# A change to a kernel

A Trainium2 kernel in raw Bass. Each change is traced through the code before it is run; then its result is given, and at the end why.

## The inputs

The reference program's inputs, by name, type and shape:

~~~text
x: float32 [2, 2048, 512]
ctx_1024: float32 [2, 77, 512]
L0_xattn_sa_wq: float32 [512, 512]
L0_xattn_sa_wk: float32 [512, 512]
L0_xattn_sa_wv: float32 [512, 512]
L0_xattn_sa_wo: float32 [512, 512]
L0_xattn_ca_wq: float32 [512, 512]
L0_xattn_ca_wk: float32 [512, 512]
L0_xattn_ca_wv: float32 [512, 512]
L0_xattn_ca_wo: float32 [512, 512]
L0_xattn_g_sa: float32 [512]
L0_xattn_b_sa: float32 [512]
L0_xattn_g_qca: float32 [512]
L0_xattn_b_qca: float32 [512]
L0_xattn_g_kca: float32 [512]
L0_xattn_b_kca: float32 [512]
L0_xattn_g_vca: float32 [512]
L0_xattn_b_vca: float32 [512]
L0_xattn_g_out: float32 [512]
L0_xattn_b_out: float32 [512]
L0_xattn_ffn_w1: float32 [2048, 512]
L0_xattn_ffn_b1: float32 [2048]
L0_xattn_ffn_w2: float32 [512, 2048]
L0_xattn_ffn_b2: float32 [512]
L1_xattn_W_qkv: float32 [1536, 512]
L1_xattn_b_qkv: float32 [1536]
L1_xattn_W_o: float32 [512, 512]
L1_xattn_b_o: float32 [512]
L1_xattn_ln_gamma: float32 [512]
L1_xattn_ln_beta: float32 [512]
~~~

## The kernel

This version passes the check below. Parts that the changes do not touch are left out, as marked.

~~~python
from contextlib import ExitStack
import concourse.bass as bass
from concourse import mybir
F32 = mybir.dt.float32
F32R = mybir.dt.float32r
ALU = mybir.AluOpType
ACT = mybir.ActivationFunctionType
AX = mybir.AxisListType
P = 128
BATCH, SEQ, D = 2, 2048, 512
CTX = 77
HEADS, DH = 16, 32
DFF = 4 * D
KC = D // P
GROUP = P // DH
CHUNK = 512
TILES = CHUNK // P
CHUNKS = SEQ // CHUNK
KT = SEQ // P
BANKS = 8
EPS = 1e-5
SCALE = float(DH) ** -0.5
STREAMS = range(BATCH)
class Tally:
    def __init__(self, sem, per, credit=False, ahead=0):
        self.sem, self.per, self.start = sem, per, per if credit else ahead
        self.given = per - ahead if credit else 0
    def at(self, it, k):
        return it * self.per + (k + self.start)
class Chain:
    def __init__(self, eng, tally, it):
        self.eng, self.tally, self.it, self.n = eng, tally, it, 0
    def link(self, ins):
        self.n += 1
        return ins.then_inc(self.tally.sem, 1)
    def settle(self, alone=None):
        value = self.tally.at(self.it, self.n)
        if alone:
            alone.wait(self.eng, self.tally.sem, value)
        else:
            self.eng.wait_ge(self.tally.sem, value)
    def end(self):
        assert self.n == self.tally.per, (self.n, self.tally.per)
class Alone:
    def __init__(self, sem):
        self.sem = sem
    def wait(self, eng, sem, value):
        eng.wait_ge(sem, value)
        eng.sem_inc(self.sem, 1)
class Ring:
# ... lines 51 to 55 left out
    def bank(self, e):
        return e % self.banks
    def free(self, it, e):
        back = e - self.banks
        r = self.readers[back]
        n = self.readers[:back % len(self.readers)].count(r) + 1 - (self.tallies[r].per if back < 0 else 0)
        return self.tallies[r].sem, self.tallies[r].at(it, n)
def split_product(pe, out, pairs):
    n = len(pairs)
    for i, ((ah, al), (bh, bl)) in enumerate(pairs):
        pe.matmul(out, ah, bh, start=(i == 0), stop=False)
        pe.matmul(out, ah, bl, start=False, stop=False)
        last = pe.matmul(out, al, bh, start=False, stop=(i == n - 1))
    return last
def transposes(pe, bank, src, kc, ident):
    for t in range(TILES):
        last = pe.transpose(bank[:, t * P:(t + 1) * P], src[:, t, kc * P:(kc + 1) * P], ident)
    return last
LN_STEPS = 3 * TILES
def make_constants(nc, ctx):
    ident = ctx.enter_context(nc.sbuf_tensor("ident", [P, P], F32))
    ones = ctx.enter_context(nc.sbuf_tensor("ones", [P, DH], F32))
    minus_half = ctx.enter_context(nc.sbuf_tensor("minus_half", [P, TILES], F32))
    made = ctx.enter_context(nc.semaphore("constants_made"))
    with nc.Block() as block:
        @block.gpsimd
        def _(pool):
            pool.memset(ones[:], 1.0).then_inc(made, 1)
            pool.memset(minus_half[:], -0.5).then_inc(made, 1)
            pool.memset(ident[:], 0.0).then_inc(made, 1)
            pool.wait_ge(made, 3)
            pool.affine_select(out=ident[:], in_=ident[:], compare_op=ALU.not_equal, fill=1.0, base=0,
                               pattern=[[-1, P]], channel_multiplier=1).then_inc(made, 1)
            pool.wait_ge(made, 4)
    sp_alone = Alone(ctx.enter_context(nc.semaphore("sync_waits")))
    dve_alone = Alone(ctx.enter_context(nc.semaphore("vector_waits")))
    return ident, ones, minus_half, sp_alone, dve_alone
def split_weights(nc, name, jobs, raw):
    with ExitStack() as ctx:
        loaded = [ctx.enter_context(nc.semaphore(f"{name}_w_loaded{i}")) for i in range(2)]
        hi_made = ctx.enter_context(nc.semaphore(f"{name}_w_hi"))
        lo_made = ctx.enter_context(nc.semaphore(f"{name}_w_lo"))
        block = ctx.enter_context(nc.Block())
        @block.sync
        def _(sp):
            for n, (src, hi, lo) in enumerate(jobs):
                if n >= 2:
                    sp.wait_ge(lo_made, n - 1)
                sp.dma_start(raw[n % 2][:], src).then_inc(loaded[n % 2], 16)
        @block.scalar
        def _(act):
            for n, (src, hi, lo) in enumerate(jobs):
                act.wait_ge(loaded[n % 2], 16 * (n // 2 + 1))
                act.activation(hi, raw[n % 2][:], ACT.Copy).then_inc(hi_made, 1)
        @block.vector
        def _(dve):
            for n, (src, hi, lo) in enumerate(jobs):
                dve.wait_ge(hi_made, n + 1)
                dve.tensor_tensor(lo, raw[n % 2][:], hi.bitcast(F32), ALU.subtract).then_inc(lo_made, 1)
            dve.wait_ge(lo_made, len(jobs))
def rows_of(a, t=TILES):
    return a.rearrange("(t p) n -> p t n", p=P)
def load_broadcast(eng, dst, src, sem):
    return eng.dma_start(dst, src.rearrange("(a n) -> a n", a=1).to_broadcast(list(dst.shape))).then_inc(sem, 16)
def project_qkv(nc, const, x, wq, wk, wv, gain_d, bias_d, scratch):
    ident, ones, minus_half, sp_alone, dve_alone = const
    xn_d, q_hi_d, q_lo_d, k_hi_d, k_lo_d, v_d = scratch
# ... lines 123 to 130 stand in the diff
        xn = [sb(f"xn{s}", [P, TILES, D]) for s in STREAMS]
        xT = [[sb(f"xT{p}{s}", [P, KC, CHUNK], F32R) for p in ("hi", "lo")] for s in STREAMS]
        stage = [{n: [sb(f"{n}T{p}{s}", [P, KC, CHUNK], F32R) for p in ("hi", "lo")] for n in "qk"} for s in STREAMS]
        vst = [sb(f"v{s}", [P, TILES, D]) for s in STREAMS]
# ... lines 135 to 272 stand in the diff
def self_attention(nc, const, scratch, oT_d):
    ident, ones, minus_half, sp_alone, dve_alone = const
    xn_d, q_hi_d, q_lo_d, k_hi_d, k_lo_d, v_d = scratch
    STACK = 3 * DH
    ROWS = STACK + 2
    STEPS = BATCH * CHUNKS
    GROUPS = HEADS // GROUP
    QBUF, PBUF = 4, 4
    UNITS = TILES * GROUP * CHUNKS
    ALL_UNITS = UNITS + 1
    UB, SB = 3, 3
    UNIT_BANKS, SCORE_BANKS, O_BANK, L_BANK = 0, UB, UB + SB, UB + SB + 1
    DIRECT = (2, 5, 8, 11, 14)
    ADDED = [kt for kt in range(KT) if kt not in DIRECT]
    ADDS = len(ADDED) - 1
    NO_UNITS, TURN_AT = 2, 12
    SLOTS = [4 * (kt != NO_UNITS) + (kt - 1 in DIRECT) for kt in range(KT)]
    EARLY = ALL_UNITS - sum(SLOTS[:TURN_AT + 1])
    assert sum(SLOTS) == ALL_UNITS
    SUMS_AT = sum(SLOTS[:NO_UNITS]) - 1
    with ExitStack() as ctx:
        def sb(name, shape, dt=F32):
            return ctx.enter_context(nc.sbuf_tensor("b_" + name, shape, dt))
        def tally(name, per, credit=False):
            return Tally(ctx.enter_context(nc.semaphore("b_" + name)), per, credit)
        kst = [sb(f"k_stack{b}", [ROWS, GROUP, SEQ], F32R) for b in STREAMS]
        qst = [sb(f"q_stack{i}", [ROWS, GROUP, CHUNK], F32R) for i in range(QBUF)]
        vt = [sb(f"v{b}", [P, KT, P]) for b in STREAMS]
        probs = [sb(f"probs{i}", [P, GROUP, CHUNK]) for i in range(PBUF)]
        part_max = [sb(f"part_max{i}", [P, TILES * GROUP, CHUNKS]) for i in range(2)]
        neg_max = [sb(f"neg_max{i}", [P, TILES * GROUP]) for i in range(2)]
        row_hi = [sb(f"row_hi{i}", [GROUP, CHUNK], F32R) for i in range(2)]
        row_lo = [sb(f"row_lo{i}", [GROUP, CHUNK], F32R) for i in range(2)]
        added = [sb(f"added{i}", [P, GROUP, CHUNK]) for i in range(2)]
        o_sb = [sb(f"o{i}", [P, CHUNK]) for i in range(2)]
        inv = [sb(f"inv{i}", [P, CHUNK]) for i in range(2)]
        psum = ctx.enter_context(nc.psum_tensor("b_psum", [P, BANKS, 512], F32))
        k_loaded = [tally(f"k_loaded{b}", 64) for b in STREAMS]
        q_loaded = [tally(f"q_loaded{i}", 48 * STEPS // QBUF) for i in range(QBUF)]
        rows_loaded = [tally(f"rows_loaded{i}", 32 * STEPS // QBUF) for i in range(QBUF)]
# ... lines 313 to 326 left out
        ones_made = ctx.enter_context(nc.semaphore("b_ones_made"))
# ... lines 328 to 333 left out
        def same_bank_before(n):
            per = STEPS * ALL_UNITS
# ... lines 336 to 338 left out
        def _(pool):
            for b in STREAMS:
                pool.memset(kst[b][STACK:ROWS].bitcast(F32), 1.0).then_inc(ones_made, 1)
            pool.sem_inc(adds.sem, adds.given)
            def body(it):
                for q in range(STEPS):
                    for i, kt in enumerate(ADDED):
                        if i == 0:
                            continue
                        n, total = q * KT + kt, added[q % 2][:]
                        pool.wait_ge(exped.sem, exped.at(it, GROUP * (n + 1)))
                        if i == 1:
                            pool.wait_ge(l_done.sem, l_done.at(it, q - 1))
                            before = probs[(q * KT + ADDED[0]) % PBUF][:]
                        else:
                            pool.wait_ge(adds.sem, adds.at(it, q * ADDS + i - 1))
                            before = total
                        pool.tensor_tensor(total, before, probs[n % PBUF][:], ALU.add).then_inc(adds.sem, 1)
# ... lines 357 to 360 left out
        def _(sp):
            sp.sem_inc(pv_done.sem, pv_done.per)
            sp.sem_inc(l_done.sem, l_done.per)
            for i in range(2):
                sp.sem_inc(o_stored[i].sem, o_stored[i].per)
# ... lines 366 to 376 left out
            def send_rows(it, q):
                sp_alone.wait(sp, rows_made.sem, rows_made.at(it, q + 1))
# ... lines 379 to 381 left out
            def store_o(it, q):
                sp_alone.wait(sp, o_made.sem, o_made.at(it, q + 1))
                sp.dma_start(oT_d[bass.ds(it * P, P), tokens(q):tokens(q) + CHUNK], o_sb[q % 2][:]).then_inc(
                    o_stored[q % 2].sem, 16)
            def body(it, last):
                for q in range(STEPS):
                    if q == 0:
                        sp_alone.wait(sp, pv_done.sem, pv_done.at(it, 0))
                        load_k(it, 1)
                    if q == CHUNKS and not last:
                        sp_alone.wait(sp, pv_done.sem, pv_done.at(it, CHUNKS * KT))
                        load_k(it + 1, 0)
                    if q + 2 < STEPS or not last:
                        sp_alone.wait(sp, pv_done.sem, pv_done.at(it, (q - 1) * KT))
                        load_q(*((it, q + 2) if q + 2 < STEPS else (it + 1, q + 2 - STEPS)))
                    if q >= 1:
                        store_o(it, q - 1)
                    if q + 1 < STEPS:
                        send_rows(it, q + 1)
                    elif not last:
                        send_rows(it + 1, 0)
                store_o(it, STEPS - 1)
# ... lines 404 to 413 left out
        def _(pe):
# ... lines 415 to 433 left out
            def body(it, last_group):
                pending = None
                for q in range(STEPS):
                    todo = iter(units_of(q, last_group))
                    def units(n):
                        for _ in range(n):
                            step, u = next(todo, (0, None))
# ... lines 441 to 493 left out
        def _(act):
# ... lines 495 to 500 left out
            def body(it):
                for q in range(STEPS):
                    for kt in range(KT):
                        n = q * KT + kt
                        act.wait_ge(pv_done.sem, pv_done.at(it, n - PBUF + 1))
                        if (kt - PBUF) % KT in ADDED:
                            step, which = (q if kt >= PBUF else q - 1), ADDED.index((kt - PBUF) % KT)
                            act.wait_ge(adds.sem, adds.at(it, step * ADDS + max(which, 1)))
                        for h in range(GROUP):
                            act.wait_ge(scored.sem, scored.at(it, GROUP * n + h + 1))
                            act.activation(probs[n % PBUF][:, h, :], psum[:, SCORE_BANKS + (GROUP * n + h) % SB, :],
                                           ACT.Exp, scale=SCALE).then_inc(exped.sem, 1)
                        if kt == 0 and q >= 1:
                            copy_o(it, q - 1)
                copy_o(it, STEPS - 1)
# ... lines 516 to 519 left out
        def _(dve):
# ... lines 521 to 548 left out
            def body(it, last):
                for q in range(STEPS):
                    todo = units_of(q, last)
                    for step, u in todo[:SUMS_AT]:
                        unit(it, step, u)
                    if q >= 1:
                        finish_o(it, q - 1)
                    for step, u in todo[SUMS_AT:]:
                        unit(it, step, u)
                finish_o(it, STEPS - 1)
# ... lines 559 to 563 left out
def context_keys(nc, const, name, ctx_d, wk_d, wv_d, norms, biases, kblk, values):
    ident, ones, minus_half, sp_alone, dve_alone = const
    with ExitStack() as ctx:
        def sb(n, shape, dt=F32):
            return ctx.enter_context(nc.sbuf_tensor(f"{name}_{n}", shape, dt))
        def sem(n):
            return ctx.enter_context(nc.semaphore(f"{name}_{n}"))
        rows = sb("ctx", [CTX, BATCH, D])
        w = [sb("wk", [P, KC, D]), sb("wv", [P, KC, D])]
        xT = [sb("kin_T", [P, KC, BATCH * CTX]), sb("vin_T", [P, KC, BATCH * CTX])]
# ... lines 574 to 577 left out
        stats, mv = sb("stats", [CTX, BATCH, 6]), sb("mv", [CTX, BATCH, 2])
        veps, rstd = sb("veps", [CTX, BATCH]), sb("rstd", [CTX, BATCH])
        psum = ctx.enter_context(nc.psum_tensor(f"{name}_psum", [P, BANKS, 512], F32))
        loaded, zeroed, veps_made, rstd_made = sem("loaded"), sem("zeroed"), sem("veps_made"), sem("rstd_made")
        steps, normed, filled, emptied = sem("vector_steps"), sem("normed"), sem("filled"), sem("emptied")
# ... lines 583 to 585 left out
        def _(sp):
            sp.dma_start(rows[:], ctx_d.rearrange("(b n) d -> n b d", b=BATCH)).then_inc(loaded, 16)
            for i, d in enumerate((wk_d, wv_d)):
                sp.dma_start(w[i][:], d.rearrange("(c p) n -> p c n", p=P)).then_inc(loaded, 16)
# ... lines 590 to 593 left out
            if biases:
                sp.dma_start(kbias[:], biases[0]).then_inc(loaded, 16)
                load_broadcast(sp, vbias[:], biases[1], loaded)
        @block.gpsimd
        def _(pool):
            pool.memset(kblk[:], 0.0).then_inc(zeroed, 1)
            if norms:
                pool.wait_ge(veps_made, 1)
                pool.tensor_tensor(rstd[:], veps[:], minus_half[0:CTX, 0:BATCH], ALU.pow).then_inc(rstd_made, 1)
        @block.vector
        def _(dve):
            chain = Chain(dve, Tally(steps, 0), 0)
            dve.wait_ge(loaded, 16 * LOADS)
            if norms:
# ... lines 608 to 613 left out
                dve.tensor_scalar(veps[:], mv[:, :, 1], EPS, None, ALU.add).then_inc(veps_made, 1)
# ... lines 615 to 619 left out
                dve.wait_ge(rstd_made, 1)
                for i in range(2):
                    for b in range(BATCH):
                        dve.scalar_tensor_tensor(y[i][:, b, :], y[i][:, b, :], rstd[:, b:b + 1], gb[i][1][:],
                                                 ALU.mult, ALU.add).then_inc(normed, 1)
            for i in range(2):
                for c in range(KC):
                    dve.wait_ge(filled, i * KC + c + 1)
                    dve.tensor_copy(xT[i][:, c, :], psum[:, i * KC + c, 0:BATCH * CTX]).then_inc(emptied, 1)
            dve.wait_ge(zeroed, 1)
            for c in range(KC):
                dve.wait_ge(filled, 2 * KC + c + 1)
                for h in range(GROUP):
                    r = slice(h * DH, (h + 1) * DH)
                    out = kblk[r, :, c, h * CTX:(h + 1) * CTX]
                    src = psum[r, c, 0:BATCH * CTX].rearrange("p (b n) -> p b n", b=BATCH)
                    if biases:
                        dve.tensor_scalar(out, src, kbias[r, c:c + 1], None, ALU.add).then_inc(emptied, 1)
                    else:
                        dve.tensor_copy(out, src).then_inc(emptied, 1)
            for b in range(BATCH):
                dve.wait_ge(filled, 3 * KC + b + 1)
                src = psum[0:CTX, KC + b, :]
                if biases:
                    dve.tensor_tensor(values[:, b, :], src, vbias[:], ALU.add).then_inc(emptied, 1)
                else:
                    dve.tensor_copy(values[:, b, :], src).then_inc(emptied, 1)
            dve.wait_ge(emptied, 2 * KC + KC * GROUP + BATCH)
        @block.tensor
        def _(pe):
            pe.wait_ge(loaded, 16 * LOADS)
            if norms:
                pe.wait_ge(normed, 2 * BATCH)
            for i in range(2):
                for c in range(KC):
# ... lines 655 to 657 left out
                    last.then_inc(filled, 1)
            pe.wait_ge(emptied, 2 * KC)
            for c in range(KC):
                for k in range(KC):
                    last = pe.matmul(psum[:, c, 0:BATCH * CTX], w[0][:, k, c * P:(c + 1) * P], xT[0][:, k, :],
                                     start=(k == 0), stop=(k == KC - 1))
                last.then_inc(filled, 1)
            for b in range(BATCH):
                for k in range(KC):
                    last = pe.matmul(psum[0:CTX, KC + b, :], xT[1][:, k, b * CTX:(b + 1) * CTX], w[1][:, k, :],
                                     start=(k == 0), stop=(k == KC - 1))
                last.then_inc(filled, 1)
def attention_order(first):
    tiles = BATCH * TILES
    places = {}
    def put(slot, place, steps):
        places.setdefault((slot, place), []).extend(steps)
    def steps(kind, ahead, s, which):
        return [(kind, ahead, s, j) for j in which]
    def projected(ahead, s, t):
        return [("out0", ahead, s, t)] + ([("n2", ahead, s, t - 1)] if t else []) + [("n1", ahead, s, t)]
    if first:
        put(4, 0, [("split", 1, 0, 0)])
        put(5, 0, projected(1, 0, 0))
        put(5, 1, projected(1, 0, 1))
        put(6, 0, projected(1, 0, 2))
        put(6, 1, projected(1, 0, 3) + [("split", 1, 1, 0), ("n2", 1, 0, 3)])
        put(7, 0, steps("turn", 1, 0, (0, 1)))
        put(7, 1, steps("turn", 1, 0, (2, 3)))
        put(8, 0, steps("q", 1, 0, (0, 1)))
        put(8, 1, steps("q", 1, 0, (2, 3)))
        put(9, 0, projected(1, 1, 0))
        put(9, 1, projected(1, 1, 1))
        put(10, 0, projected(1, 1, 2))
        put(10, 1, projected(1, 1, 3) + [("n2", 1, 1, 3)])
        put(0, 0, steps("turn", 0, 1, range(KC)))
        put(1, 0, steps("q", 0, 1, (0,)))
        put(2, 0, steps("q", 0, 1, (1,)))
        put(3, 0, steps("q", 0, 1, (2,)))
        put(3, 1, steps("q", 0, 1, (3,)))
    else:
        for ahead, s, turn, q in ((0, 1, 10, (0, 0, 1, 2)), (1, 0, 4, (5, 6, 8, 9))):
# ... lines 700 to 706 stand in the diff
            return [(kind, tile, g) for g in groups] if 0 <= tile < tiles else []
        if not first and i in (2, 2 + TILES):
            order.append(("residual", (i - 2) // TILES, 0))
        order += at("soft", i - 1) + at("scores", i) + ([] if first else at("n2", i - 4))
        order += at("pT", i - 2, (0, 1)) + at("out", i - 3) + at("pT", i - 2, (2,)) + places.get((i, 0), [])
        order += at("pT", i - 2, (3,)) + at("exp", i) + places.get((i, 1), []) + at("pv", i - 2)
    return order
def cross_attention(nc, const, name, first, x_d, out_d, oT_d, wo0_d, wq_d, wo_d, vectors, q_bias_d, kblk, values):
    ident, ones, minus_half, sp_alone, dve_alone = const
    GW = GROUP * CTX
    N = BATCH * TILES
    with ExitStack() as ctx:
        def sb(n, shape, dt=F32):
            return ctx.enter_context(nc.sbuf_tensor(f"{name}_{n}", shape, dt))
        def tally(n, per, credit=False):
            return Tally(ctx.enter_context(nc.semaphore(f"{name}_{n}")), per, credit)
        weights = ([("wo0", wo0_d)] if first else []) + [("wq", wq_d), ("wo", wo_d)]
        w = {n: (sb(n + "_hi", [P, KC, D], F32R), sb(n + "_lo", [P, KC, D], F32R)) for n, _ in weights}
        vec = [sb(f"vec{i}", [P, D]) for i in range(len(vectors))]
        q_bias = None if first else sb("q_bias", [P, KC])
        oT = sb("oT", [P, KC, CHUNK]) if first else None
        xin = sb("xin", [P, TILES, D]) if first else None
        x = [sb(f"x{s}", [P, TILES, D]) for s in STREAMS]
        xT = [[sb(f"xT{p}{s}", [P, KC, CHUNK], F32R) for p in ("hi", "lo")] for s in STREAMS]
        qT = [sb(f"qT{s}", [P, KC, CHUNK]) for s in STREAMS]
        probs = [sb(f"probs{i}", [P, HEADS, CTX]) for i in range(3)]
        pT = sb("pT", [CTX, HEADS, P])
        o2T = [[sb(f"o2T{p}{i}", [P, KC, P], F32R) for p in ("hi", "lo")] for i in range(2)]
        y = [sb(f"y{s}", [P, TILES, D]) for s in STREAMS]
        row_max = sb("row_max", [P, HEADS])
        row_sum, row_inv = ([sb(f"{n}{i}", [P, HEADS]) for i in range(2)] for n in ("row_sum", "row_inv"))
        stats, mv = sb("stats", [P, TILES, 6]), sb("mv", [P, TILES, 2])
        veps, rstd = sb("veps", [P, TILES]), sb("rstd", [P, TILES])
        psum = ctx.enter_context(nc.psum_tensor(f"{name}_psum", [P, BANKS, 512], F32))
        RING = 2
        PREP_BANKS, ATT_BANKS, S_BANK = 0, RING, 2 * RING
        split_weights(nc, name, [(d.rearrange("(c p) n -> p c n", p=P), w[n][0][:], w[n][1][:]) for n, d in weights], qT)
        order = attention_order(first)
        prep = [(kind, s, j) for s in STREAMS for kind in (("out0",) if first else ()) + ("turn", "q")
                for j in range(4)]
# ... lines 747 to 754 left out
        def was_read(it, e):
            events, readers, read = (prep, prep_readers, prep_read) if e in prep else (att, att_readers, att_read)
# ... lines 757 to 766 left out
        veps_made, rstd_made, normed = tally("veps_made", N), tally("rstd_made", N), tally("normed", N)
# ... lines 768 to 771 left out
        stored = [tally(f"stored{s}", 16, True) for s in STREAMS]
        params = ctx.enter_context(nc.semaphore(f"{name}_params"))
# ... lines 774 to 787 left out
        def run(eng, prepare, attend):
            for kind, _, s, j in start:
                prepare(0, kind, s, j)
            def body(it, last):
                for e in order:
                    if is_prep(e):
                        kind, ahead, s, j = e
                        if not (last and ahead):
                            prepare(it + 1 if ahead else it, kind, s, j)
                    else:
                        attend(it, *e)
# ... lines 799 to 802 left out
        def _(sp):
            for s in STREAMS:
                sp.sem_inc(stored[s].sem, stored[s].per)
            for v, d in zip(vec, vectors):
                load_broadcast(sp, v[:], d, params)
            if not first:
                sp.dma_start(q_bias[:], q_bias_d).then_inc(params, 16)
            def tokens(it, s):
                return bass.ds(it * CHUNK + s * SEQ, CHUNK)
            def load_oT(it, s, wait=True):
                if wait:
                    sp_alone.wait(sp, oT_lo.sem, oT_lo.at(it, s))
                sp.dma_start(oT[:], oT_d[:, tokens(it, s)].rearrange("(c p) n -> p c n", p=P)).then_inc(oT_loaded.sem, 16)
            def load_xin(it, s, wait=True):
                if wait:
                    sp_alone.wait(sp, *was_read(it - 1 + s, ("out0", 1 - s, TILES - 1)))
                sp.dma_start(xin[:], rows_of(x_d[tokens(it, s), :])).then_inc(xin_loaded.sem, 16)
            def load_x(it, s, wait=True):
                if wait:
                    sp_alone.wait(sp, *was_read(it - 1, ("turn", s, KC - 1)))
                sp.dma_start(x[s][:], rows_of(x_d[tokens(it, s), :])).then_inc(x_loaded[s].sem, 16)
            def load_y(it, s):
                sp_alone.wait(sp, stored[s].sem, stored[s].at(it, 0))
# ... lines 826 to 832 left out
            def body(it, last):
                if first and not last:
                    load_oT(it + 1, 0)
                    load_xin(it + 1, 0)
                    load_oT(it + 1, 1)
                if not first and not last:
                    load_x(it + 1, 0)
                    load_x(it + 1, 1)
                store(it, 0)
                if not last:
                    load_xin(it + 1, 1) if first else load_y(it + 1, 0)
                store(it, 1)
                if not first and not last:
                    load_y(it + 1, 1)
# ... lines 847 to 861 left out
        def _(pool):
            def inverse_root(it, n, t):
                pool.wait_ge(veps_made.sem, veps_made.at(it, n + 1))
                pool.tensor_tensor(rstd[:, t:t + 1], veps[:, t:t + 1], minus_half[:, 0:1], ALU.pow).then_inc(
                    rstd_made.sem, 1)
# ... lines 867 to 885 left out
        def _(pe):
# ... lines 887 to 912 left out
            def attend(it, kind, i, g):
# ... lines 914 to 939 left out
                else:
                    pe.wait_ge(*was_read(it, ("pv", i, 0)))
                    hi, lo = o2T[i % 2]
# ... lines 943 to 947 left out
        def _(act):
# ... lines 949 to 984 left out
        def _(dve):
# ... lines 986 to 1027 left out
            def attend(it, kind, i, g):
# ... lines 1029 to 1046 left out
                elif kind == "pv":
                    n = att.index((kind, i, g))
                    dve.wait_ge(pv_hi.sem, pv_hi.at(it, i + 1))
                    hi, lo = (a[:].rearrange("p c n -> p (c n)") for a in o2T[i % 2])
# ... lines 1051 to 1070 left out
def mlp(nc, const, x_d, out_d, w1_d, w2_d, b1_d, b2_d, gain_d, bias_d):
    ident, ones, minus_half, sp_alone, dve_alone = const
    PART = 2
    PARTS = DFF // P // PART
    RING, ACC = 4, 4
    SLOTS = range(2)
    N = BATCH * CHUNKS // 2
    with ExitStack() as ctx:
        def sb(n, shape, dt=F32):
            return ctx.enter_context(nc.sbuf_tensor(f"m_{n}", shape, dt))
        def tally(n, per, credit=False, ahead=0):
            return Tally(ctx.enter_context(nc.semaphore(f"m_{n}")), per, credit, ahead)
        w1 = [sb(f"w1_{p}", [P, KC, DFF], F32R) for p in ("hi", "lo")]
        w2 = [sb(f"w2_{p}", [P, DFF // P, D], F32R) for p in ("hi", "lo")]
        gain, bias, b2 = sb("gain", [P, D]), sb("bias", [P, D]), sb("b2", [P, D])
# ... lines 1086 to 1088 left out
        hT = [sb(f"hT_{p}", [P, KC, CHUNK], F32R) for p in ("hi", "lo")]
        relu = [sb(f"relu{i}", [P, CHUNK]) for i in range(2)]
        hidden = [[sb(f"hidden_{p}{i}", [P, PART, CHUNK], F32R) for p in ("hi", "lo")] for i in range(2)]
        stats, mv = sb("stats", [P, TILES, 6]), sb("mv", [P, TILES, 2])
        veps, rstd = sb("veps", [P, TILES]), sb("rstd", [P, TILES])
        psum = ctx.enter_context(nc.psum_tensor("m_psum", [P, BANKS, 512], F32))
        jobs = [(w1_d[k * P:(k + 1) * P, :], w1[0][:, k, :], w1[1][:, k, :]) for k in range(KC)]
        raw = [x[0][:].rearrange("p t n -> p (t n)"), x[1][:].rearrange("p t n -> p (t n)")]
        split_weights(nc, "m1", jobs, raw)
        jobs = [(w2_d[k * 4 * P:(k + 1) * 4 * P, :].rearrange("(c p) n -> p c n", p=P),
                 w2[0][:, 4 * k:4 * k + 4, :], w2[1][:, 4 * k:4 * k + 4, :]) for k in range(KC)]
        split_weights(nc, "m2", jobs, x)
        MADE = PARTS * PART
        EVENTS = MADE + KC
        d_emptied = tally("vector_emptied", 2 * KC, True, KC)
        a_emptied = tally("scalar_emptied", 2 * MADE, True)
        ring = Ring(RING, ("A" * MADE + "D" * KC) * 2, {"D": d_emptied, "A": a_emptied})
        filled = tally("filled", 2 * EVENTS, ahead=KC)
        hi_made = tally("hT_hi_made", 2 * KC, ahead=KC)
        hidden_made = tally("hidden_made", 2 * MADE, True)
        split = tally("hidden_hi_made", 2 * MADE)
        part_used = tally("part_used", 2 * PARTS, True)
        out_emptied = tally("out_emptied", 2 * TILES, True)
        loaded = [tally(f"loaded{s}", 16) for s in SLOTS]
        stored = [tally(f"stored{s}", 16, True) for s in SLOTS]
        steps = tally("vector_steps", 2 * LN_STEPS, ahead=LN_STEPS)
        veps_made, rstd_made = tally("veps_made", 2, ahead=1), tally("rstd_made", 2, ahead=1)
# ... lines 1116 to 1118 left out
        params = ctx.enter_context(nc.semaphore("m_params"))
        block = ctx.enter_context(nc.Block())
        def event(s, j):
            return s * EVENTS + j
# ... lines 1123 to 1133 left out
            def body(it, last):
                for s in SLOTS:
                    if s == 0:
                        load(it, 1)
                    elif not last:
                        load(it + 1, 0)
                    sp_alone.wait(sp, out_emptied.sem, out_emptied.at(it, (s + 1) * TILES))
                    sp.dma_start(rows_of(out_d[bass.ds(it * (2 * CHUNK) + s * CHUNK, CHUNK), :]), x[s][:]).then_inc(
                        stored[s].sem, 16)
# ... lines 1143 to 1151 left out
            def norm(it, s, k):
                pool.wait_ge(veps_made.sem, veps_made.at(it, k))
                pool.tensor_tensor(rstd[:], veps[:], minus_half[:], ALU.pow).then_inc(rstd_made.sem, 1)
                pool.wait_ge(x_read.sem, x_read.at(it, k))
                pool.tensor_tensor(x[s][:], x[s][:], b2[:].unsqueeze(1).to_broadcast([P, TILES, D]),
                                   ALU.add).then_inc(b2_added.sem, 1)
# ... lines 1158 to 1192 left out
            def body(it, last):
                for s in SLOTS:
                    pe.wait_ge(d_emptied.sem, d_emptied.at(it, s * KC))
                    up(it, s, 0)
                    for part in range(1, PARTS):
                        up(it, s, part)
                        down(it, s, part - 1)
                    if s == 0 or not last:
                        turn(it, s, event(s, MADE))
                    down(it, s, PARTS - 1)
# ... lines 1203 to 1214 left out
            def body(it, last):
                for s in SLOTS:
                    for j in range(MADE):
                        e, n = event(s, j), s * MADE + j
                        act.wait_ge(filled.sem, filled.at(it, e + 1))
                        act.wait_ge(hidden_made.sem, hidden_made.at(it, n - 1))
                        act.activation(relu[j % 2][:], psum[:, ring.bank(e), :], ACT.Relu,
                                       bias=b1[:, j:j + 1]).then_inc(a_emptied.sem, 1)
                    if s == 0 or not last:
                        turn(it, s, event(s, MADE))
# ... lines 1225 to 1233 left out
            def norm(it, s, k, chain):
                x_ = x[s]
                dve.wait_ge(loaded[s].sem, loaded[s].at(it + 1 if k == 2 else it, 16))
                for t in range(TILES):
                    chain.link(dve.bn_stats(stats[:, t, :], x_[:, t, :]))
                chain.settle(dve_alone)
                for t in range(TILES):
                    chain.link(dve.bn_aggr(mv[:, t, :], stats[:, t, :]))
                chain.settle()
                dve.tensor_scalar(veps[:], mv[:, :, 1], EPS, None, ALU.add).then_inc(veps_made.sem, 1)
                for t in range(TILES):
                    last = chain.link(dve.scalar_tensor_tensor(h[:, t, :], x_[:, t, :], mv[:, t, 0:1], gain[:],
                                                               ALU.subtract, ALU.mult))
                chain.settle()
                dve.sem_inc(x_read.sem, 1)
                dve.wait_ge(rstd_made.sem, rstd_made.at(it, k))
                for t in range(TILES):
                    last = dve.scalar_tensor_tensor(h[:, t, :], h[:, t, :], rstd[:, t:t + 1], bias[:],
                                                    ALU.mult, ALU.add)
                last.then_inc(h_made.sem, 1)
# ... lines 1254 to 1289 left out
        xn, v = dram("xn_scratch", [tokens, D]), dram("v_scratch", [tokens, D])
# ... lines 1291 to 1345 left out
~~~

## The check

Each version is built for the chip and then run in the instruction-level simulator with its race detector on. The run must end, and the outputs must be finite and agree with the reference within bounds. A version can fail by a data race, a semaphore race, a deadlock, NaN or inf, wrong values, a read of memory that it has not written, or a refusal by the build. The simulator fills memory that was never written with NaN and refuses most reads of bytes that still belong to an earlier tile. The race detector takes semaphore waits and drains, with what follows from them, as order. Queue order serves between TensorE's matmuls and transposes, except in the row-tile case below; on another engine it does not order a compute instruction's write after an earlier compute instruction's read, whatever the distance. It also counts as data races, when nothing orders them, two engines on one PSUM bank and 32-partition quadrant, reads included; two matmuls from different row tiles of one tiling mode into one bank and quadrant; and two Pool instructions in which different Q7 cores both read or both write the same 16 partitions, the cores being counted from each operand's start partition. A wait on an engine's compute instruction covers its earlier compute instructions. Most reads of SBUF or PSUM bytes last written under another tensor's name are refused, padding included.

## Change 1, to the kernel above

~~~diff
--- before.py
+++ after.py
@@ -123,8 +123,8 @@
     with ExitStack() as ctx:
         def sb(name, shape, dt=F32):
             return ctx.enter_context(nc.sbuf_tensor("a_" + name, shape, dt))
-        def tally(name, per, credit=False):
-            return Tally(ctx.enter_context(nc.semaphore("a_" + name)), per, credit)
+        def tally(name, per, credit=False, ahead=0):
+            return Tally(ctx.enter_context(nc.semaphore("a_" + name)), per, credit, ahead)
         w = {n: (sb(f"w{n}_hi", [P, KC, D], F32R), sb(f"w{n}_lo", [P, KC, D], F32R)) for n in "qkv"}
         gain, bias = sb("gain", [P, D]), sb("bias", [P, D])
         xin = [sb(f"xin{s}", [P, TILES, D]) for s in STREAMS]
@@ -135,138 +135,191 @@
         stats, mv = sb("stats", [P, TILES, 6]), sb("mv", [P, TILES, 2])
         veps, rstd = sb("veps", [P, TILES]), sb("rstd", [P, TILES])
         psum = ctx.enter_context(nc.psum_tensor("a_psum", [P, BANKS, 512], F32))
-        raw = [xin[0][:].rearrange("p t n -> p (t n)"), xin[1][:].rearrange("p t n -> p (t n)")]
-        jobs = []
-        for n, src in (("q", wq), ("k", wk), ("v", wv)):
-            jobs.append((src.rearrange("(c p) n -> p c n", p=P),
-                         w[n][0][:], w[n][1][:]))
-        split_weights(nc, "a", jobs, xin)
+        raws = (stage[1]["q"][0], stage[1]["k"][0], stage[1]["k"][1])
+        jobs = [(src.rearrange("(c p) n -> p c n", p=P), raw[:].bitcast(F32), w[n][0][:], w[n][1][:])
+                for n, src, raw in zip("qkv", (wq, wk, wv), raws)]
         PER_STREAM = 4 * 4
         params = ctx.enter_context(nc.semaphore("a_params"))
+        w_loaded, w_hi, w_lo = (ctx.enter_context(nc.semaphore("a_w_" + n)) for n in ("loaded", "hi", "lo"))
         loaded = [tally(f"x_loaded{s}", 16) for s in STREAMS]
         normed = [tally(f"normed{s}", 1, True) for s in STREAMS]
-        filled = tally("bank_filled", 2 * PER_STREAM)
-        hi_made = tally("hi_made", 2 * 12)
-        emptied = tally("bank_emptied", 2 * PER_STREAM, True)
-        steps = tally("vector_steps", 2 * LN_STEPS)
-        veps_made = tally("veps_made", 2)
-        rstd_made = tally("rstd_made", 2)
+        filled = tally("bank_filled", 2 * PER_STREAM, ahead=KC)
+        hi_made = tally("hi_made", 2 * 12, ahead=KC)
+        emptied = tally("bank_emptied", 2 * PER_STREAM, True, ahead=KC)
+        steps = tally("vector_steps", 2 * LN_STEPS, ahead=LN_STEPS)
+        veps_made = tally("veps_made", 2, ahead=1)
+        rstd_made = tally("rstd_made", 2, ahead=1)
         stored = [{n: tally(f"{n}_stored{s}", 16 * (2 if n in "qk" else 1), True) for n in ("xn", "q", "k", "v")}
                   for s in STREAMS]
         ring = Ring(BANKS, "D" * (2 * PER_STREAM), {"D": emptied})
         block = ctx.enter_context(nc.Block())
-        def event(s, j):
-            return s * PER_STREAM + j
+        def events(s, last):
+            kinds = ("q", "k", "v") if last and s == 1 else ("q", "k", "turn", "v")
+            return [(kind, 1 - s if kind == "turn" else s, c, s * PER_STREAM + 4 * n + c, s * 12 + 4 * n + c)
+                    for n, kind in enumerate(kinds) for c in range(4)]
+        first_turn = [("turn", 0, c, c - KC, c - KC) for c in range(KC)]
+        def iterations(eng, body):
+            with eng.Fori(0, CHUNKS - 1) as it:
+                body(it, False)
+            body(CHUNKS - 1, True)
         @block.scalar
         def _(act):
+            def load_x(it, s):
+                act.wait_ge(normed[s].sem, normed[s].at(it, 0))
+                act.dma_start(xin[s][:], rows_of(x[bass.ds(it * CHUNK + s * SEQ, CHUNK), :])).then_inc(loaded[s].sem, 16)
+            def split(n):
+                src, raw, hi, lo = jobs[n]
+                act.wait_ge(w_loaded, 16 * (n + 1))
+                act.activation(hi, raw, ACT.Copy).then_inc(w_hi, 1)
+            def step(it, kind, s, c, e, n):
+                if kind == "v":
+                    return
+                hi = xT[s][0] if kind == "turn" else stage[s][kind][0]
+                if kind in "qk" and c == 0:
+                    act.wait_ge(stored[s][kind].sem, stored[s][kind].at(it, 0))
+                act.wait_ge(filled.sem, filled.at(it, e + 1))
+                act.activation(hi[:, c, :], psum[:, ring.bank(e), :], ACT.Copy).then_inc(hi_made.sem, 1)
+            def body(it, last):
+                for s in STREAMS:
+                    if not last:
+                        load_x(it + 1, s)
+                    for event in events(s, last):
+                        step(it, *event)
+            for s in STREAMS:
+                act.sem_inc(normed[s].sem, normed[s].per)
+                load_x(0, s)
             load_broadcast(act, gain[:], gain_d, params)
             load_broadcast(act, bias[:], bias_d, params)
-            for s in STREAMS:
-                act.sem_inc(normed[s].sem, normed[s].per)
-            with act.Fori(0, CHUNKS) as it:
-                for s in STREAMS:
-                    act.wait_ge(normed[s].sem, normed[s].at(it, 0))
-                    act.dma_start(xin[s][:], rows_of(x[bass.ds(it * CHUNK + s * SEQ, CHUNK), :])).then_inc(loaded[s].sem, 16)
-                for s in STREAMS:
-                    for j in range(12):
-                        e = event(s, j)
-                        part, c = divmod(j, 4)
-                        hi = (xT[s][0], stage[s]["q"][0], stage[s]["k"][0])[part]
-                        if part and c == 0:
-                            st = stored[s]["qk"[part - 1]]
-                            act.wait_ge(st.sem, st.at(it, 0))
-                        act.wait_ge(filled.sem, filled.at(it, e + 1))
-                        act.activation(hi[:, c, :], psum[:, ring.bank(e), :], ACT.Copy).then_inc(hi_made.sem, 1)
+            split(0)
+            split(1)
+            for event in first_turn:
+                step(0, *event)
+            split(2)
+            act.wait_ge(w_lo, len(jobs))
+            iterations(act, body)
         @block.gpsimd
         def _(pool):
-            with pool.Fori(0, CHUNKS) as it:
-                for s in STREAMS:
-                    pool.wait_ge(veps_made.sem, veps_made.at(it, s + 1))
-                    pool.tensor_tensor(rstd[:], veps[:], minus_half[:], ALU.pow).then_inc(rstd_made.sem, 1)
+            def inverse_root(it, n):
+                pool.wait_ge(veps_made.sem, veps_made.at(it, n))
+                pool.tensor_tensor(rstd[:], veps[:], minus_half[:], ALU.pow).then_inc(rstd_made.sem, 1)
+            def body(it, last):
+                inverse_root(it, 1)
+                if not last:
+                    inverse_root(it, 2)
+            inverse_root(0, 0)
+            iterations(pool, body)
         @block.vector
         def _(dve):
-            dve.sem_inc(emptied.sem, emptied.per)
-            dve.wait_ge(params, 32)
-            with dve.Fori(0, CHUNKS) as it:
+            def norm(chain, it, s, n):
+                dve.wait_ge(loaded[s].sem, loaded[s].at(it, 16))
+                dve.wait_ge(stored[s]["xn"].sem, stored[s]["xn"].at(it, 0))
+                x_, y_ = xin[s], xn[s]
+                for t in range(TILES):
+                    chain.link(dve.bn_stats(stats[:, t, :], x_[:, t, :]))
+                chain.settle(dve_alone)
+                for t in range(TILES):
+                    chain.link(dve.bn_aggr(mv[:, t, :], stats[:, t, :]))
+                chain.settle()
+                dve.tensor_scalar(veps[:], mv[:, :, 1], EPS, None, ALU.add).then_inc(veps_made.sem, 1)
+                for t in range(TILES):
+                    chain.link(dve.scalar_tensor_tensor(y_[:, t, :], x_[:, t, :], mv[:, t, 0:1], gain[:],
+                                                        ALU.subtract, ALU.mult))
+                chain.settle()
+                dve.wait_ge(rstd_made.sem, rstd_made.at(chain.it, n))
+                for t in range(TILES):
+                    last = dve.scalar_tensor_tensor(y_[:, t, :], y_[:, t, :], rstd[:, t:t + 1], bias[:],
+                                                    ALU.mult, ALU.add)
+                last.then_inc(normed[s].sem, 1)
+            def split(n):
+                src, raw, hi, lo = jobs[n]
+                dve.wait_ge(w_hi, n + 1)
+                dve.tensor_tensor(lo, raw, hi.bitcast(F32), ALU.subtract).then_inc(w_lo, 1)
+            def step(it, kind, s, c, e, n):
+                bank = psum[:, ring.bank(e), :]
+                if kind == "v":
+                    if c == 0:
+                        dve.wait_ge(stored[s]["v"].sem, stored[s]["v"].at(it, 0))
+                    dve.wait_ge(filled.sem, filled.at(it, e + 1))
+                    dve.tensor_copy(vst[s][:, c, :], bank).then_inc(emptied.sem, 1)
+                    return
+                hi, lo = xT[s] if kind == "turn" else stage[s][kind]
+                if kind in "qk" and c == 0:
+                    dve.wait_ge(stored[s][kind].sem, stored[s][kind].at(it, 0))
+                dve.wait_ge(hi_made.sem, hi_made.at(it, n + 1))
+                dve.tensor_tensor(lo[:, c, :], bank, hi[:, c, :].bitcast(F32), ALU.subtract).then_inc(emptied.sem, 1)
+            def body(it, last):
                 chain = Chain(dve, steps, it)
                 for s in STREAMS:
-                    dve.wait_ge(loaded[s].sem, loaded[s].at(it, 16))
-                    dve.wait_ge(stored[s]["xn"].sem, stored[s]["xn"].at(it, 0))
-                    x_, y_ = xin[s], xn[s]
-                    for t in range(TILES):
-                        chain.link(dve.bn_stats(stats[:, t, :], x_[:, t, :]))
-                    chain.settle(dve_alone)
-                    for t in range(TILES):
-                        chain.link(dve.bn_aggr(mv[:, t, :], stats[:, t, :]))
-                    chain.settle()
-                    dve.tensor_scalar(veps[:], mv[:, :, 1], EPS, None, ALU.add).then_inc(veps_made.sem, 1)
-                    for t in range(TILES):
-                        chain.link(dve.scalar_tensor_tensor(y_[:, t, :], x_[:, t, :], mv[:, t, 0:1], gain[:],
-                                                            ALU.subtract, ALU.mult))
-                    chain.settle()
-                    dve.wait_ge(rstd_made.sem, rstd_made.at(it, s + 1))
-                    for t in range(TILES):
-                        last = dve.scalar_tensor_tensor(y_[:, t, :], y_[:, t, :], rstd[:, t:t + 1], bias[:],
-                                                        ALU.mult, ALU.add)
-                    last.then_inc(normed[s].sem, 1)
-                    for j in range(PER_STREAM):
-                        e = event(s, j)
-                        part, c = divmod(j, 4)
-                        if part < 3:
-                            hi, lo = (xT[s], stage[s]["q"], stage[s]["k"])[part]
-                            if part and c == 0:
-                                st = stored[s]["qk"[part - 1]]
-                                dve.wait_ge(st.sem, st.at(it, 0))
-                            dve.wait_ge(hi_made.sem, hi_made.at(it, s * 12 + j + 1))
-                            dve.tensor_tensor(lo[:, c, :], psum[:, ring.bank(e), :], hi[:, c, :].bitcast(F32),
-                                              ALU.subtract).then_inc(emptied.sem, 1)
-                        else:
-                            if c == 0:
-                                dve.wait_ge(stored[s]["v"].sem, stored[s]["v"].at(it, 0))
-                            dve.wait_ge(filled.sem, filled.at(it, e + 1))
-                            dve.tensor_copy(vst[s][:, c, :], psum[:, ring.bank(e), :]).then_inc(emptied.sem, 1)
+                    for event in events(s, last):
+                        if event[0] == "k" and event[2] == 0 and not (last and s == 1):
+                            norm(chain, it + s, 1 - s, s + 1)
+                        step(it, *event)
+            dve.sem_inc(emptied.sem, emptied.given)
+            dve.wait_ge(params, 32)
+            chain = Chain(dve, steps, 0)
+            chain.n = -LN_STEPS
+            norm(chain, 0, 0, 0)
+            split(0)
+            split(1)
+            for event in first_turn:
+                step(0, *event)
+            split(2)
+            iterations(dve, body)
         @block.tensor
         def _(pe):
-            with pe.Fori(0, CHUNKS) as it:
+            def step(it, kind, s, c, e, n):
+                bank = psum[:, ring.bank(e), :]
+                if e >= 0:
+                    pe.wait_ge(*ring.free(it, e))
+                if kind == "turn":
+                    if c == 0:
+                        ahead = 1 if s == 0 and e >= 0 else 0
+                        pe.wait_ge(normed[s].sem, normed[s].at(it + ahead, 1))
+                    last = transposes(pe, bank, xn[s], c, ident[:])
+                elif kind == "v":
+                    wh, wl = w["v"]
+                    last = split_product(pe, bank, [
+                        ((xT[s][0][:, k, c * P:(c + 1) * P], xT[s][1][:, k, c * P:(c + 1) * P]),
+                         (wh[:, k, :], wl[:, k, :])) for k in range(KC)])
+                else:
+                    if kind == "q" and c == 0:
+                        turned = PER_STREAM - 4 if s == 1 else -4
+                        pe.wait_ge(emptied.sem, emptied.at(it, turned))
+                    wh, wl = w[kind]
+                    last = split_product(pe, bank, [
+                        ((wh[:, k, c * P:(c + 1) * P], wl[:, k, c * P:(c + 1) * P]),
+                         (xT[s][0][:, k, :], xT[s][1][:, k, :])) for k in range(KC)])
+                last.then_inc(filled.sem, 1)
+            def body(it, last):
                 for s in STREAMS:
-                    pe.wait_ge(normed[s].sem, normed[s].at(it, 1))
-                    for j in range(PER_STREAM):
-                        e = event(s, j)
-                        part, c = divmod(j, 4)
-                        bank = psum[:, ring.bank(e), :]
-                        pe.wait_ge(*ring.free(it, e))
-                        if part == 0:
-                            last = transposes(pe, bank, xn[s], c, ident[:])
-                        elif part < 3:
-                            if part == 1 and c == 0:
-                                pe.wait_ge(emptied.sem, emptied.at(it, event(s, 4)))
-                            wh, wl = w["qk"[part - 1]]
-                            last = split_product(pe, bank, [
-                                ((wh[:, k, c * P:(c + 1) * P], wl[:, k, c * P:(c + 1) * P]),
-                                 (xT[s][0][:, k, :], xT[s][1][:, k, :])) for k in range(KC)])
-                        else:
-                            wh, wl = w["v"]
-                            last = split_product(pe, bank, [
-                                ((xT[s][0][:, k, c * P:(c + 1) * P], xT[s][1][:, k, c * P:(c + 1) * P]),
-                                 (wh[:, k, :], wl[:, k, :])) for k in range(KC)])
-                        last.then_inc(filled.sem, 1)
+                    for event in events(s, last):
+                        step(it, *event)
+            for event in first_turn:
+                step(0, *event)
+            pe.wait_ge(w_lo, len(jobs))
+            pe.wait_ge(emptied.sem, emptied.per)
+            iterations(pe, body)
         @block.sync
         def _(sp):
+            for n, (src, raw, hi, lo) in enumerate(jobs):
+                sp.dma_start(raw, src).then_inc(w_loaded, 16)
             for s in STREAMS:
                 for n in ("xn", "q", "k", "v"):
                     sp.sem_inc(stored[s][n].sem, stored[s][n].per)
-            with sp.Fori(0, CHUNKS) as it:
+            def body(it, last):
                 for s in STREAMS:
                     tokens = bass.ds(it * CHUNK + s * SEQ, CHUNK)
+                    end = {kind: e + 1 for kind, _, c, e, _ in events(s, last) if c == 3}
                     sp_alone.wait(sp, normed[s].sem, normed[s].at(it, 1))
                     sp.dma_start(rows_of(xn_d[tokens, :]), xn[s][:]).then_inc(stored[s]["xn"].sem, 16)
-                    for part, (n, hi_d, lo_d) in enumerate((("q", q_hi_d, q_lo_d), ("k", k_hi_d, k_lo_d))):
-                        sp_alone.wait(sp, emptied.sem, emptied.at(it, event(s, 4 * part + 8)))
+                    for n, hi_d, lo_d in (("q", q_hi_d, q_lo_d), ("k", k_hi_d, k_lo_d)):
+                        sp_alone.wait(sp, emptied.sem, emptied.at(it, end[n]))
                         for d, buf in zip((hi_d, lo_d), stage[s][n]):
                             sp.dma_start(d[:, tokens].rearrange("(c p) n -> p c n", p=P),
                                          buf[:].bitcast(F32)).then_inc(stored[s][n].sem, 16)
-                    sp_alone.wait(sp, emptied.sem, emptied.at(it, event(s, 16)))
+                    sp_alone.wait(sp, emptied.sem, emptied.at(it, end["v"]))
                     sp.dma_start(rows_of(v_d[tokens, :]), vst[s][:]).then_inc(stored[s]["v"].sem, 16)
+            iterations(sp, body)
             for s in STREAMS:
                 for n in ("xn", "q", "k", "v"):
                     sp_alone.wait(sp, stored[s][n].sem, stored[s][n].at(CHUNKS, 0))
@@ -700,7 +753,7 @@
             put(turn, 0, steps("turn", 1, s, (0, 1)))
             put(turn, 1, steps("turn", 1, s, (2, 3)))
             for c in range(KC):
-                put(q[c], 0, steps("q", ahead, s, (c,)))
+                put(q[c], 1, steps("q", ahead, s, (c,)))
     order = []
     for i in range(tiles + 4):
         def at(kind, tile, groups=(0,)):
~~~

### Trace

1. The hunks, in order.
 - `tally` in `project_qkv` gains `ahead`.
 - Weight splitting leaves `split_weights`. `raws` becomes `stage[1]["q"][0]`, `stage[1]["k"][0]`, `stage[1]["k"][1]`, and the semaphores `w_loaded`, `w_hi`, `w_lo` are new.
 - `filled`, `hi_made`, `emptied`, `steps`, `veps_made`, `rstd_made` get `ahead`.
 - Events become q, k, turn of the other stream, v. The last trip is peeled and `first_turn` uses e = -4..-1.
 - Scalar, gpsimd, vector, tensor and sync blocks are rewritten to that order.
 - `attention_order`, second variant: q steps move from place 0 to place 1.

2. Tally arithmetic. `emptied` has per 32, start 32, given 28. The four first-turn subtracts take it to 32, which is `pe.wait_ge(emptied.sem, emptied.per)`. `filled.at(0, e+1)` for e = -4 is 4-3 = 1. `hi_made.at(0, n+1)` for n = -4 is 1. A full trip adds 32 events and 24 hi copies. In the last trip s=1 has q 16..19, k 20..23, v 24..27, so the numbering stays contiguous. These agree.

3. Ring banks. `ring.free(0, 0)`: back = -8, n = 24+1-32 = -7, value 25, met by the 28 given; bank 0 is unused. e = 4 gives value 29, the first first-turn subtract, and -4 % 8 = 4 is the same bank. e = 8 gives back 0, n = 1, value 33. A middle trip continues by 32. Each bank is released by the subtract or copy that read it, so PSUM order holds.

4. Do the products read `xT` before it is split? For s=1, `turned` is 12: turn(1) sits at e = 8..11, so 12 is exact. For s=0 it is -4, value 32·it+28, which is e = 27 of the previous trip, the end of turn(0). Trip 0 is covered by the wait for 32. The overwriting turn writes `xT[1-s]`, whose last product was v one section earlier. The scalar wait on `filled` covers that earlier TensorE work, and the vector engine follows by `hi_made`. Closed.

5. The norm buffers. The prologue norm sets `chain.n = -LN_STEPS`, so it settles at 4, 8, 12 with start 12. Body trip 0 settles at 16, 20, 24, then 28, 32, 36. `rstd_made.at(0,0)` = 1, then 2 and 3; the pool waits `veps_made` with the same numbers. The pool's `rstd` overwrite waits on `veps`, issued after the previous norm's last reads, and a wait covers earlier instructions. In the last trip only s=0 norms, and pool skips index 2. `xn[0]` for it+1 waits `stored` at it+1, after the store of trip it. TensorE's transposes of `xn[0]` precede the `hi_made` the vector engine has already waited for. Closed.

6. Input loads. `load_x(it+1, s)` waits `normed[s]` ≥ it+2, i.e. norm(it, s) finished. For s=1 that norm runs before the vector engine's k section of s=0, while scalar has already made those k copies in order; no cycle appears. `norm(it+1, 0)` needs `loaded[0]` from the load issued at the head of body(it). Closed.

7. Reuse of the stage buffers. Are the raw weights overwritten before they are read? Scalar waits `w_lo` ≥ 3 before its first body copy, which covers the vector reads. The vector write into `stage[1]["k"][1]` waits on `hi_made`, which scalar issues after that wait. Shapes match: [128, 4, 512] both. The DMA writes the same tensor's name, bitcast to F32, before the read, so no unwritten bytes arise if the load wait is sound.

8. Is the load wait sound? Sync issues, with nothing between them:
 `sp.dma_start(raw, src).then_inc(w_loaded, 16)`
 for n = 0, 1, 2. Scalar then does
 `act.wait_ge(w_loaded, 16 * (n + 1))`
 and reads `raw` by `act.activation(hi, raw, ACT.Copy)`. For n = 0 the threshold is 16, but three DMAs are in flight on the one semaphore, with a possible total of 48. The 16 can be made of increments from DMA 1 or 2, for instance 10 from DMA 0 and 6 from DMA 1. For n = 1 the threshold 32 can be met with DMA 2's increments standing in. Only n = 2, threshold 48, is exact.

9. Could the one sync queue order them? The Trainium skill's page DMA: Bandwidth & Descriptors states that completion is not FIFO per issuing engine, and that two DMAs in flight sharing a semaphore let "wait sem ≥ 16·(k+1)" pass before DMA k has landed; it records stale data on chip. So queue order does not close it. The removed `split_weights` call alternated two semaphores `loaded[n % 2]` and held job n behind `lo_made` ≥ n-1, so a semaphore never had two DMAs in flight. The replacement lost both. Other shared semaphores, such as `params` (32 in full) and the q/k `stored` pairs, are waited at totals. The fault stands: a wait that different increments can meet, with an unordered read of `raw` behind it.

10. Sync stores. `end` gives q 4, k 8, v 16 for s=0 and 20, 24, 32 for s=1 (v 28 last). For q and k, `emptied.at(it, e+1)` follows the vector subtract, itself after the scalar copy; for v it follows the vector `tensor_copy`. Closed.

11. `attention_order`. Stream 1's q steps stay in slots 0, 0, 1, 2, now place 1; `scores` of tile 4 comes at slot 4. Stream 0's q stay at 5, 6, 8, 9 for the next trip, after turn at 4. All compute engines walk the same list, and the prep sequence is unchanged. The left-out `was_read` lines hold the rest.

12. Forecast. The counters, banks and buffer reuse agree by hand. The one fault is `w_loaded`: three unordered DMA completions against waits at 16 and 32. It is met at the start of the first phase, independent of data, and its class is a semaphore race; the data race on `raw` is only its consequence.

Verdict before the run: it fails with a semaphore race (chance of passing: 9 in 100).

### Result

The version failed with a semaphore race.

~~~text
SemaphoreRace: Activation (I-84) waits for semaphore $104 a_w_loaded >= 16, which can be met by SP (I-1428) (incremented it to 16) and also by SP (I-1430) (incremented it to 48): on hardware the wait may pass after either.
~~~

## Trying a fix

Steps 8 and 9 found it: Activation I-84 is the wait of split(0), `a_w_loaded` >= 16 on semaphore $104; SP I-1428 and I-1430 are loads sharing it, reaching 16 and 48. Giving each of these loads its own semaphore cures it, keeping the early, unblocked loads.

~~~diff
--- before.py
+++ after.py
@@ -141,5 +141,6 @@
         PER_STREAM = 4 * 4
         params = ctx.enter_context(nc.semaphore("a_params"))
-        w_loaded, w_hi, w_lo = (ctx.enter_context(nc.semaphore("a_w_" + n)) for n in ("loaded", "hi", "lo"))
+        w_loaded = [ctx.enter_context(nc.semaphore(f"a_w_loaded{n}")) for n in range(len(jobs))]
+        w_hi, w_lo = (ctx.enter_context(nc.semaphore("a_w_" + n)) for n in ("hi", "lo"))
         loaded = [tally(f"x_loaded{s}", 16) for s in STREAMS]
         normed = [tally(f"normed{s}", 1, True) for s in STREAMS]
@@ -170,5 +171,5 @@
             def split(n):
                 src, raw, hi, lo = jobs[n]
-                act.wait_ge(w_loaded, 16 * (n + 1))
+                act.wait_ge(w_loaded[n], 16)
                 act.activation(hi, raw, ACT.Copy).then_inc(w_hi, 1)
             def step(it, kind, s, c, e, n):
@@ -303,5 +304,5 @@
         def _(sp):
             for n, (src, raw, hi, lo) in enumerate(jobs):
-                sp.dma_start(raw, src).then_inc(w_loaded, 16)
+                sp.dma_start(raw, src).then_inc(w_loaded[n], 16)
             for s in STREAMS:
                 for n in ("xn", "q", "k", "v"):
~~~

Each semaphore now receives only one DMA's 16 increments, so a wait for 16 means that exact raw tensor has landed. The vector reads follow through `w_hi`, and the stage buffers stay held by `w_lo`. Two more semaphores are taken, out of the 256 on the core, of which some are reserved. The remaining risk is a second fault in the rewritten event order or the moved q steps; the printed counts agree, so passing is likely. Chance of passing: 86 in 100.

The patched version passed the check.

The pass confirms the cause and the three hunks together; no hunk was tested alone, and the patched version was not run on a chip. It cures the fault: 16 on `w_loaded[n]` can come only from load n. No order is added between the loads, so all three still go out at once and the change is kept whole; the price is two more semaphores.

## Why change 1 failed

The rule that decides the case is in the Trainium skill's DMA page: completion is not FIFO per issuing engine, so with two DMAs in flight on one semaphore a partial threshold can pass early. A run on a chip could go wrong too: that page records stale data on trn2 from this pattern, so the `ACT.Copy` could read bytes of `raw` that its load has not yet written. Before the change, `loaded[n % 2]` with `sp.wait_ge(lo_made, n - 1)` protected these lines.

The trace in hindsight. Step 8 decided it, and step 9 closed the queue-order escape with the DMA page.



Step 11 rested on the left-out `was_read` lines and said so; the pass of the patched version shows only that the simulator found no fault there. Step 12 named the data race on `raw` as a consequence; the per-load semaphores order that read too.

To carry over. When a change drops the waits between DMAs that share a semaphore, or merges their semaphores, check for each wait on it that every increment the wait does not count is ordered after the wait or after the increments that it counts.
